# A change to a kernel

A Trainium2 kernel in Tile. Each change is traced through the code before it is run; then its result is given, and at the end why.

## The inputs

From the reference program:

~~~python
kernel_name = 'mk_seq_preln_d1_jaxref_r8_56d71a'
_drawn_inputs = setup_inputs
def setup_inputs(seed: int=0):
    np.random.seed(seed)
    _w = jnp.asarray
    def _L0_attn_setup():
        import math
        import jax, jax.numpy as jnp
        import numpy as np
        B, T, H = (2, 256, 128)
        NH, WINDOW = (16, 32)
        HD = H // NH
        key = jax.random.key(seed)
        ks = jax.random.split(key, 4)
        x = jax.random.normal(ks[0], (B, T, H), dtype=jnp.float32)
        W_qkv = jax.random.normal(ks[1], (H, 3 * H), dtype=jnp.float32) * (1.0 / math.sqrt(H))
        b_qkv = jnp.zeros((3 * H,), dtype=jnp.float32)
        W_out = jax.random.normal(ks[2], (H, H), dtype=jnp.float32) * (1.0 / math.sqrt(H))
        b_out = jnp.zeros((H,), dtype=jnp.float32)
        return {'x': x, 'W_qkv': W_qkv, 'b_qkv': b_qkv, 'W_out': W_out, 'b_out': b_out}
    _L0_attn_in = _L0_attn_setup()
    def _L0_ffn_setup():
        import jax, jax.numpy as jnp
        import numpy as np
        DIM = 128
        HID = 512
        E = 8
        TOPK = 2
        ALPHA = 2.0
        B, T = (1, 256)
        DOWN_SCALE = 0.01
        key = jax.random.key(seed)
        ks = jax.random.split(key, 8)
        s = 1.0 / np.sqrt(DIM)
        sh = 1.0 / np.sqrt(HID)
        return {'x': jax.random.normal(ks[0], (B, T, DIM), jnp.float32), 'w_router': jax.random.uniform(ks[1], (DIM, E), jnp.float32, -s, s), 'w_up': jax.random.uniform(ks[2], (E - 1, DIM, HID), jnp.float32, -s, s), 'w_gate': jax.random.uniform(ks[3], (E - 1, DIM, HID), jnp.float32, -s, s), 'w_down': jax.random.normal(ks[4], (E - 1, HID, DIM), jnp.float32) * DOWN_SCALE, 'ws_up': jax.random.uniform(ks[5], (DIM, HID), jnp.float32, -s, s), 'ws_gate': jax.random.uniform(ks[6], (DIM, HID), jnp.float32, -s, s), 'ws_down': jax.random.normal(ks[7], (HID, DIM), jnp.float32) * DOWN_SCALE}
    _L0_ffn_in = _L0_ffn_setup()
    _d = {'L0_attn_x': _L0_attn_in['x'], 'L0_attn_W_qkv': _L0_attn_in['W_qkv'], 'L0_attn_b_qkv': _L0_attn_in['b_qkv'], 'L0_attn_W_out': _L0_attn_in['W_out'], 'L0_attn_b_out': _L0_attn_in['b_out'], 'L0_ffn_w_router': _L0_ffn_in['w_router'], 'L0_ffn_w_up': _L0_ffn_in['w_up'], 'L0_ffn_w_gate': _L0_ffn_in['w_gate'], 'L0_ffn_w_down': _L0_ffn_in['w_down'], 'L0_ffn_ws_up': _L0_ffn_in['ws_up'], 'L0_ffn_ws_gate': _L0_ffn_in['ws_gate'], 'L0_ffn_ws_down': _L0_ffn_in['ws_down']}
    _x0 = _d['L0_attn_x']
    _d['L0_attn_x'] = jax.random.normal(jax.random.fold_in(jax.random.key(seed), 1), (8, 512, 128), dtype=_x0.dtype)
    del _x0
    return _d
def setup_inputs(seed=0):
    import zlib
    import numpy as np
    out = dict(_drawn_inputs(seed))
    spreads = {'L0_attn_b_qkv': (0.0, 0.1), 'L0_attn_b_out': (0.0, 0.1)}
    factors = {'L0_ffn_w_router': 3.015,
     'L0_ffn_w_up': 2.869,
     'L0_ffn_w_gate': 2.977,
     'L0_ffn_w_down': 2.875}
    for name, (base, spread) in spreads.items():
        noise = np.random.default_rng([zlib.crc32(name.encode()), seed]).standard_normal(out[name].shape)
        drawn = base * np.exp(spread * noise) if base else spread * noise
        out[name] = jnp.asarray(drawn.astype(out[name].dtype))
    for name, factor in factors.items():
        out[name] = (out[name] * factor).astype(out[name].dtype)
    return out
~~~

## The kernel

This version passes the check below.

~~~python
import math
from contextlib import ExitStack
import concourse.bass as bass
import concourse.tile as tile
from concourse import mybir
from concourse.bass import ds
from concourse.masks import make_identity
from concourse._compat import with_exitstack
F32 = mybir.dt.float32
F32R = mybir.dt.float32r
BF16 = mybir.dt.bfloat16
I32 = mybir.dt.int32
AF = mybir.ActivationFunctionType
ALU = mybir.AluOpType
AX = mybir.AxisListType
PSUM = bass.MemoryType.PSUM
DRAM = bass.MemoryType.DRAM
P = 128
NEG = -1.0e30
WARM = (10, 2, 4)
FILL = (0, 1, 1, 1, 1, 1, 1, 0, 2, 0, 1, 1, 0)
def attention(ctx, tc, ps, x, wpk_d, x2a, rows, x2nT, lg, ident, late_setup, filler, man):
    nc = tc.nc
    B, T, D = x.shape
    TH = 256
    HB = T // TH
    NT2 = TH // P
    NQ = TH // 32
    NH = B * HB
    NU = NH * 4
    KC = TH + 32
    SC = 1.0 / math.sqrt(8.0)
    with ExitStack() as c:
        w1 = c.enter_context(tc.tile_pool(name="a_w1", bufs=1))
        w2 = c.enter_context(tc.tile_pool(name="a_w2", bufs=2))
        w3 = c.enter_context(tc.tile_pool(name="a_w3", bufs=3))
        dp = c.enter_context(tc.tile_pool(name="a_dp", bufs=3, space=DRAM))
        dp1 = c.enter_context(tc.tile_pool(name="a_dp1", bufs=1, space=DRAM))
        st = {}
        nhalf = w1.tile([P, NT2], F32, name="nhalf")
        wpk = w1.tile([P, wpk_d.shape[1]], F32, name="wpk")
        wqkv, wout, bo, wr, bqk = (
            wpk[:, 0:384], wpk[:, 384:512], wpk[:, 512:640], wpk[:, 640:648], wpk[:, 648:651]
        )
        qb_t = [w1.tile([P, 2, 4, 4, TH], BF16, name=f"qbd{i}") for i in range(2)]
        kb_t = [w1.tile([P, 2, 4, KC], BF16, name=f"kb{i}") for i in range(2)]
        vs_t = [w1.tile([P, NT2, 288], F32, name=f"vs{i}") for i in range(2)]
        v2_t = [w1.tile([P, NQ * 144 + 56], F32, name=f"v2{i}") for i in range(2)]
        vd_t = [dp1.tile([T + 32, 288], F32, name=f"vd{i}") for i in range(3)]
        mk = w1.tile([P, 96], BF16, name="mk")
        def xslice(H):
            return x2a[:, NT2 * H : NT2 * H + NT2, :]
        def load_x(H):
            b, hf = divmod(H, HB)
            nc.sync.dma_start(xslice(H), x[b, TH * hf : TH * hf + TH].rearrange("(t p) d -> p t d", p=P))
        def ln_stats(src, H, tag, fast=False):
            st_ = w2.tile([P, NT2, 6], F32, tag=f"st{tag}", name=f"st{tag}_{H}")
            mv = w2.tile([P, NT2, 2], F32, tag=f"mv{tag}", name=f"mv{tag}_{H}")
            ve = w2.tile([P, NT2], F32, tag=f"ve{tag}", name=f"ve{tag}_{H}")
            rs = w2.tile([P, NT2], F32, tag=f"rs{tag}", name=f"rs{tag}_{H}")
            for t in range(NT2):
                nc.vector.bn_stats(st_[:, t, :], src[:, t])
            for t in range(NT2):
                nc.vector.bn_aggr(mv[:, t, :], st_[:, t, :])
            (nc.vector if fast else nc.gpsimd).tensor_scalar(ve, mv[:, :, 1], 1e-5, None, op0=ALU.add)
            nc.gpsimd.tensor_tensor(rs, ve, nhalf, op=ALU.pow)
            st["ln", tag, H] = mv, rs
        def ln_norm(src, dst, H, tag):
            mv, rs = st.pop(("ln", tag, H))
            for t in range(NT2):
                if t % 2 == 0 or H < 3:
                    nc.vector.tensor_scalar(
                        dst[:, t], src[:, t], mv[:, t, 0:1], rs[:, t : t + 1], op0=ALU.subtract, op1=ALU.mult
                    )
                    continue
                nm = w2.tile([P, 1], F32, tag=f"nm{tag}", name=f"nm{tag}_{H}")
                nc.vector.scalar_tensor_tensor(nm, mv[:, t, 0:1], -1.0, rs[:, t : t + 1], op0=ALU.mult, op1=ALU.mult)
                nc.scalar.activation(dst[:, t], src[:, t], AF.Identity, bias=nm, scale=rs[:, t : t + 1])
        def prep_n(H):
            xn = w2.tile([P, NT2, D], F32, tag="xn", name=f"xn{H}")
            ln_norm(xslice(H), xn, H, "a")
            st["xn", H] = xn
        def prep_b(H):
            xn = st.pop(("xn", H))
            pt = ps.tile([P, 512], F32, tag="m", bufs=2, name=f"pxT{H}")
            for t in range(NT2):
                nc.tensor.transpose(pt[:, P * t : P * t + P], xn[:, t], ident)
            xT = w2.tile([P, TH], F32, tag="xT", name=f"xT{H}")
            nc.scalar.copy(xT, pt[:, :TH])
            st["xT", H] = xT
            st["qk", H] = w2.tile([P, 2, 4, TH], BF16, tag="qk", name=f"qk{H}")
            st["d", H, 0] = dp.tile([2, P, 3, TH], BF16, tag="qd", name=f"qd{H}")
            if H % HB == 0:
                st["kd", H // HB] = dp.tile([2, P, 3, T], BF16, tag="kd", name=f"kd{H}")
            st["d", H, 1] = st["kd", H // HB][:, :, :, TH * (H % HB) : TH * (H % HB) + TH]
        def prep_c(H, w):
            pq = ps.tile([P, 512], F32, tag="m", bufs=2, name=f"pq{H}_{w}")[:, :TH]
            nc.tensor.matmul(pq, wqkv[:, P * w : P * w + P], st["xT", H], start=True, stop=True)
            p3 = st["qk", H][:, w]
            hi = p3[:, 2 * w]
            rm = w2.tile([P, TH], F32, tag="rm", name=f"rm{H}_{w}")
            ro = rm
            if w == 0:
                hi, ro, pq = (
                    hi.rearrange("p (q n) -> p n q", q=32),
                    rm.rearrange("p (q n) -> p n q", q=32),
                    pq.rearrange("p (n q) -> p n q", q=32),
                )
            nc.scalar.activation(hi, pq, AF.Identity, bias=bqk[:, w : w + 1])
            st["c", H, w] = (ro, pq, hi, rm)
        def prep_s(H, *ws, fast=False):
            r = []
            for w in ws:
                ro, pq, hi, rm = st.pop(("c", H, w))
                nc.vector.scalar_tensor_tensor(ro, pq, bqk[:, w : w + 1], hi, op0=ALU.add, op1=ALU.subtract)
                p3 = st["qk", H][:, w]
                h, h2, m, l = (p3[:, k] for k in ((0, 1, 2, 3), (2, 3, 1, 0))[w])
                (nc.scalar.copy if fast else nc.gpsimd.tensor_copy)(m, rm)
                r.append((rm, h, h2, m, l))
            for rm, h, h2, m, l in r:
                nc.vector.tensor_copy(h2, h)
            for rm, h, h2, m, l in r:
                (nc.vector if fast else nc.gpsimd).tensor_sub(l, rm, m)
        def write_qk(H, w):
            for k in (1, 0):
                o = k if w else 1 - k
                nc.sync.dma_start(st["d", H, w][k], st["qk", H][:, w, o : o + 3])
        def prep_d(H):
            xT = st.pop(("xT", H))
            pv = ps.tile([P, 512], F32, tag="m", bufs=2, name=f"pv{H}")
            for t in range(NT2):
                nc.tensor.matmul(
                    pv[:, P * t : P * t + P], xT[:, P * t : P * t + P], wqkv[:, 2 * P : 3 * P],
                    start=True, stop=True,
                )
            for g2 in range(2):
                nc.scalar.copy(
                    vs_t[H % 2].rearrange("p t (a gp b h e) -> p a b t gp h e", a=2, gp=2, b=2, e=9)[:, g2, g2][
                        :, :, :, :, 0:8
                    ],
                    pv[:, : P * NT2].rearrange("p (t gp b h e) -> p b t gp h e", t=NT2, gp=2, b=2, e=8)[:, g2],
                )
        def write_v(H):
            b, hf = divmod(H, HB)
            nc.sync.dma_start(
                vd_t[b % 3][32 + TH * hf : 32 + TH * hf + TH, :].rearrange("(t p) e -> p t e", p=P), vs_t[H % 2]
            )
        def load_k(H):
            b, hf = divmod(H, HB)
            src = st["kd", b].rearrange("c (g r) s t -> (r s) (c g) t", g=4)
            o = 0 if hf else 32
            nc.sync.dma_start(
                kb_t[H % 2][0:96].rearrange("p c g t -> p (c g) t")[:, :, o:KC],
                src[:, :, TH * hf + o - 32 : TH * hf + TH],
            )
        def load_q(H):
            qb = qb_t[H % 2]
            for h4 in range(4):
                nc.sync.dma_start(
                    qb[24 * h4 : 24 * h4 + 24].rearrange("p c g h t -> p (c g) h t")[:, :, h4, :],
                    st["d", H, 0].rearrange("c (g h d) s t -> h (d s) (c g) t", g=4, h=4)[h4],
                )
        def load_v(H):
            b, hf = divmod(H, HB)
            vd = vd_t[b % 3]
            for g2 in range(2):
                src = bass.AP(
                    tensor=vd.tensor,
                    offset=vd.offset + TH * hf * 288 + g2 * 144,
                    ap=[[288, 64], [32 * 288, NQ], [1, 144]],
                )
                nc.sync.dma_start(
                    v2_t[H % 2][64 * g2 : 64 * g2 + 64, : 144 * NQ].rearrange("p (n e) -> p n e", e=144), src
                )
        def scores(i):
            H, n = divmod(i, 4)
            qb, kb = qb_t[H % 2], kb_t[H % 2]
            psc = ps.tile([P, 2, 4, 64], F32, tag="s", bufs=2, name=f"ps{i}")
            for j in range(2):
                tq = 2 * n + j
                for g in range(4):
                    for cc in range(2):
                        r = P if cc == j else 96
                        nc.tensor.matmul(
                            psc[:, j, g, :],
                            qb[0:r, cc, g].rearrange("p h (q n) -> p n (h q)", q=32)[:, tq],
                            kb[0:r, cc, g, 32 * tq : 32 * tq + 64],
                            start=cc == 0, stop=cc == 1,
                        )
            st["ps", i] = psc
        def softmax_a(i):
            pss = st.pop(("ps", i)).rearrange("p j g c -> p (j g) c")
            mx = w3.tile([P, 8], F32, tag="mx", name=f"mx{i}")
            nc.vector.tensor_reduce(mx, pss, axis=AX.X, op=ALU.max)
            st["mx", i] = pss, mx
        def softmax_s(i):
            pss, mx = st.pop(("mx", i))
            sm = w3.tile([P, 8, 64], F32, tag="sm", name=f"sm{i}")
            nc.vector.tensor_tensor(sm, pss, mx.unsqueeze(2).broadcast_to([P, 8, 64]), op=ALU.subtract)
            st["sm", i] = sm
        def softmax_b(i):
            pe = w3.tile([P, 512], F32, tag="pe", name=f"pe{i}")
            nc.scalar.activation(pe, st.pop(("sm", i)).rearrange("p s c -> p (s c)"), AF.Exp, scale=SC)
            st["pe", i] = pe
        def transp(i):
            pe = st.pop(("pe", i))
            ptp = ps.tile([P, 512], F32, tag="t", bufs=2, name=f"pt{i}")
            for k in range(4):
                nc.tensor.transpose(ptp[:, P * k : P * k + P], pe[:, P * k : P * k + P], ident)
            st["ptp", i] = ptp
        def transp_b(i):
            pT = w3.tile([P, 512], F32, tag="pT", name=f"pT{i}")
            nc.scalar.copy(pT, st.pop(("ptp", i)))
            st["pT", i] = pT
        def attv(i):
            H, n = divmod(i, 4)
            pT = st.pop(("pT", i))
            v2 = v2_t[H % 2]
            pa = ps.tile([P, 2, 2, P], F32, tag="v", bufs=1, name=f"pa{i}")
            for j in range(2):
                for gp in range(2):
                    k = 2 * j + gp
                    nc.tensor.matmul(
                        pa[:, j, gp],
                        pT[:, P * k : P * k + P],
                        v2[:, 144 * (2 * n + j) + 72 * gp : 144 * (2 * n + j) + 72 * gp + P],
                        start=True, stop=True,
                    )
            st["pa", i] = pa
        def attv_b(i):
            pa = st.pop(("pa", i))
            if i % 2 == 0:
                st["av", i // 2] = w3.tile([P, 2, 8, 9], F32, tag="av", name=f"av{i}")
            av = st["av", i // 2]
            for h4 in range(4):
                nc.scalar.copy(
                    av[32 * h4 : 32 * h4 + 32, i % 2].rearrange("p (a b) e -> p a b e", b=2),
                    pa[32 * h4 : 32 * h4 + 32, :, :, :72].rearrange("p j a (b h e) -> p (j a) b h e", b=2, e=9)[
                        :, :, :, h4
                    ],
                )
        def post_a(k):
            avs = st["av", k].rearrange("p u s e -> p (u s) e")
            rc = w3.tile([P, 16], F32, tag="rc", name=f"rc{k}")
            nc.vector.reciprocal(rc, avs[:, :, 8])
            ob = w3.tile([P, 128], F32, tag="ob", name=f"ob{k}")
            nc.gpsimd.tensor_tensor(
                ob.rearrange("p (s e) -> p s e", e=8), avs[:, :, 0:8],
                rc.unsqueeze(2).broadcast_to([P, 16, 8]), op=ALU.mult,
            )
            st["ob", k] = ob
        def post_b(k):
            oT = w3.tile([P, 128], F32, tag="oT", name=f"oT{k}")
            nc.vector.transpose(oT, st.pop(("ob", k)))
            st["oT", k] = oT
        def post_c(k):
            po = ps.tile([P, 512], F32, tag="o", bufs=1, name=f"po{k}")
            nc.tensor.matmul(po[:, :D], st.pop(("oT", k)), wout, start=True, stop=True)
            st["po", k] = po
        def post_d(k):
            nc.vector.tensor_add(x2a[:, k], x2a[:, k], st.pop(("po", k))[:, :D])
        def add_bo(H):
            nc.gpsimd.tensor_add(xslice(H), xslice(H), bo.unsqueeze(1).broadcast_to([P, NT2, D]))
        def rsl(H):
            return rows[:, NT2 * H : NT2 * H + NT2, 0:D]
        def router(H):
            pt = ps.tile([P, 512], F32, tag="o", bufs=1, name=f"pyT{H}")
            for t in range(NT2):
                nc.tensor.transpose(pt[:, P * t : P * t + P], rsl(H)[:, t], ident)
            nc.scalar.copy(x2nT[:, TH * H : TH * H + TH], pt[:, :TH])
        def router_b(H):
            pl = ps.tile([P, 512], F32, tag="o", bufs=1, name=f"pl{H}")
            for t in range(NT2):
                k = NT2 * H + t
                nc.tensor.matmul(pl[:, 8 * t : 8 * t + 8], x2nT[:, P * k : P * k + P], wr, start=True, stop=True)
            nc.scalar.copy(
                lg[:, NT2 * H : NT2 * H + NT2, :], pl[:, : 8 * NT2].rearrange("p (t e) -> p t e", e=8)
            )
        def setup_k(i):
            k = kb_t[i]
            for cc in range(2):
                m = k[96:128, cc]
                nc.vector.tensor_copy(
                    m[:, :, :TH].rearrange("p g (n q) -> p g n q", q=64),
                    mk[96:128, 32 * cc : 32 * cc + 64].unsqueeze(1).unsqueeze(1).broadcast_to([32, 4, TH // 64, 64]),
                )
                nc.vector.tensor_copy(
                    m[:, :, TH:KC], mk[96:128, 32 * cc : 32 * cc + 32].unsqueeze(1).broadcast_to([32, 4, 32])
                )
            if i == 0:
                nc.vector.memset(k[0:96].rearrange("p c g t -> p (c g) t")[:, :, 0:32], 0.0)
                nc.vector.memset(k[96:128, 0, :, 0:32], NEG)
        def zero_q(i, cc):
            nc.gpsimd.memset(qb_t[i][0:96, cc].bitcast(F32), 0.0)
        def ones_v(i):
            for g2 in range(2):
                nc.gpsimd.memset(
                    vs_t[i].rearrange("p t (a gp b h e) -> p a b t gp h e", a=2, gp=2, b=2, e=9)[:, g2, g2][
                        :, :, :, :, 8:9
                    ],
                    1.0,
                )
        man1 = ExitStack()
        man1.enter_context(tc.manual_schedule())
        load_x(0)
        nc.sync.dma_start(wpk, wpk_d)
        load_x(1)
        nc.vector.memset(nhalf, -0.5)
        mkf = w1.tile([P, 64], F32, name="mkf")
        nc.vector.memset(mkf[96:128], 0.0)
        nc.vector.memset(vs_t[0], 0.0)
        pw = ps.tile([P, 512], F32, tag="s", bufs=2, name="warm")
        def warm(n):
            for k in range(n):
                nc.tensor.matmul(
                    pw, nc.const_aps.tensor(1.0, [P, P], BF16), nc.const_aps.tensor(1.0, [P, 512], BF16),
                    start=True, stop=True,
                )
        warm(WARM[0])
        make_identity(nc, ident)
        prv, own = mkf[96:128, 0:32], mkf[96:128, 32:64]
        nc.gpsimd.affine_select(prv, prv, pattern=[[1, 32]], base=0, channel_multiplier=-1, compare_op=ALU.is_gt, fill=NEG)
        nc.gpsimd.affine_select(own, own, pattern=[[-1, 32]], base=0, channel_multiplier=1, compare_op=ALU.is_ge, fill=NEG)
        nc.scalar.copy(
            qb_t[0][96:128, 0, 0].rearrange("p h (q n) -> p h q n", q=32),
            ident[96:128, 96:128].unsqueeze(1).unsqueeze(3).broadcast_to([32, 4, 32, NQ]),
        )
        nc.scalar.copy(
            qb_t[0][0:96, 1].rearrange("p g h t -> p (g h t)").bitcast(F32), nc.const_aps.tensor(0.0, [96, 8 * TH], F32)
        )
        for i in range(3):
            nc.sync.dma_start(vd_t[i][0:32, :], vs_t[0][0:32, 0, :])
        qi = qb_t[0][96:128, 0, 0].rearrange("p h t -> p (h t)").unsqueeze(1)
        nc.sync.dma_start(
            qb_t[0][96:128].rearrange("p c g h t -> p (c g) (h t)")[:, 1:8], qi.broadcast_to([32, 7, 4 * TH])
        )
        nc.sync.dma_start(
            qb_t[1][96:128].rearrange("p c g h t -> p (c g) (h t)"), qi.broadcast_to([32, 8, 4 * TH])
        )
        load_x(2)
        load_x(3)
        nc.vector.tensor_copy(mk[96:128, 0:64], mkf[96:128])
        nc.vector.tensor_copy(mk[96:128, 64:96], prv)
        ln_stats(xslice(0), 0, "a", True)
        prep_n(0)
        prep_b(0)
        bvb = w1.tile([P, P], F32, name="bvb")
        nc.vector.tensor_copy(bvb, bqk[:, 2:3].broadcast_to([P, P]))
        ln_stats(xslice(1), 1, "a", True)
        prep_n(1)
        prep_c(0, 0)
        prep_c(0, 1)
        zero_q(0, 0)
        prep_s(0, 0, 1, fast=True)
        write_qk(0, 0)
        write_qk(0, 1)
        ln_stats(xslice(2), 2, "a", True)
        ones_v(0)
        prep_b(1)
        prep_d(0)
        pb = ps.tile([P, 512], F32, tag="o", bufs=1, name="pb")
        nc.tensor.matmul(pb[:, :D], bvb, wout, start=True, stop=True)
        nc.vector.tensor_add(bo, bo, pb[:, :D])
        prep_c(1, 1)
        prep_c(1, 0)
        prep_n(2)
        load_q(0)
        load_k(0)
        prep_s(1, 1, 0, fast=True)
        prep_b(2)
        setup_k(0)
        nc.vector.memset(vs_t[1], 0.0)
        ones_v(1)
        zero_q(1, 0)
        zero_q(1, 1)
        write_qk(1, 1)
        write_qk(1, 0)
        prep_d(1)
        prep_c(2, 1)
        prep_c(2, 0)
        write_v(0)
        load_k(1)
        load_q(1)
        load_v(0)
        write_v(1)
        warm(WARM[1])
        setup_k(1)
        for v in v2_t:
            nc.vector.memset(v[:, NQ * 144 :], 0.0)
        warm(WARM[2])
        def ok(H):
            return 0 <= H < NH
        def even(i, d):
            return i >= d and (i - d) % 2 == 0 and (i - d) // 2 < 2 * NH
        for i in range(NU + len(FILL)):
            H, n = divmod(i, 4)
            if i == NU:
                man1.close()
                man.enter_context(tc.manual_schedule(engines={mybir.EngineType.PE}))
            if 0 <= i - 4 < NU:
                attv_b(i - 4)
            if 0 <= i - 1 < NU:
                softmax_b(i - 1)
            if 0 <= i - 2 < NU:
                transp(i - 2)
                transp_b(i - 2)
            if i < NU:
                scores(i)
            if even(i, 8):
                post_d((i - 8) // 2)
            if n in (2, 3) and ok(H + 2):
                prep_s(H + 2, 3 - n)
            if n == 0 and ok(H + 4):
                load_x(H + 4)
            if n == 1 and ok(H + 3):
                ln_stats(xslice(H + 3), H + 3, "a")
            if n == 0 and ok(H - 3):
                ln_stats(xslice(H - 3), H - 3, "b")
            if n == 0 and H and ok(H + 2):
                prep_b(H + 2)
            if n in (1, 2) and H and ok(H + 2):
                prep_c(H + 2, 2 - n)
            if n == 3 and ok(H + 2):
                prep_d(H + 2)
            if n == 2 and ok(H - 3):
                router(H - 3)
            if n == 0 and ok(H - 4):
                router_b(H - 4)
            if n == 3 and ok(H + 3):
                prep_n(H + 3)
            if n == 1 and ok(H - 3):
                ln_norm(xslice(H - 3), rsl(H - 3), H - 3, "b")
            if n == 3 and ok(H + 2):
                write_qk(H + 2, 1)
            if n == 0 and H and ok(H + 1):
                write_qk(H + 1, 0)
                write_v(H + 1)
                load_k(H + 1)
            if n == 1 and H and ok(H + 1):
                load_q(H + 1)
            if n == 3 and ok(H + 1):
                load_v(H + 1)
            if n == 1 and ok(H):
                add_bo(H)
            if i < NU:
                softmax_a(i)
            if even(i, 6):
                post_a((i - 6) // 2)
            if even(i, 7):
                post_b((i - 7) // 2)
            if i < NU:
                softmax_s(i)
            if 0 <= i - 3 < NU:
                attv(i - 3)
            if even(i, 7):
                post_c((i - 7) // 2)
            if i >= NU:
                filler(FILL[i - NU])
            if i >= 13 and i % 4 == 1:
                late_setup((i - 13) // 4)
SL = 256
HL = 128
def ffn(ctx, tc, ps, sh, x2a, rows, x2nT, lg, ident, xs_d, w_ug, w_down, out, NT, NH):
    nc = tc.nc
    D = 128
    NB = NT // P
    U32 = mybir.dt.uint32
    NE = w_ug.shape[0]
    NF = max((NT + (HL - 1) * (NE - j) - j) // SL for j in range(NE + 1))
    NS = NF + NE
    split, filler, sg_t, man, shs = sh
    with ExitStack() as c:
        w1 = c.enter_context(tc.tile_pool(name="b_w1", bufs=1))
        w2 = c.enter_context(tc.tile_pool(name="b_w2", bufs=2))
        w3 = c.enter_context(tc.tile_pool(name="b_w3", bufs=3))
        w6 = c.enter_context(tc.tile_pool(name="b_w6", bufs=6))
        S3 = [P, NB, 8]
        k8 = w1.tile([P, 8], F32, name="k8")
        nc.gpsimd.iota(k8, pattern=[[-1, 8]], base=8, channel_multiplier=0, allow_small_or_imprecise_dtypes=True)
        sid = w1.tile([P, NS], F32, name="sid")
        for o, n in ((0, NF), (NF, NE)):
            nc.gpsimd.iota(
                sid[:, o : o + n], pattern=[[1, n]], base=0, channel_multiplier=0, allow_small_or_imprecise_dtypes=True
            )
        pid = w1.tile([P, 1], F32, name="pid")
        nc.gpsimd.iota(pid, pattern=[[0, 1]], base=0, channel_multiplier=1, allow_small_or_imprecise_dtypes=True)
        uo = w1.tile([P, 2, P], BF16, name="uo")
        uof = w1.tile([P, P], F32, name="uof")
        nc.vector.memset(uof, 1.0)
        nc.vector.tensor_copy(uo[:, 1], uof)
        nc.gpsimd.affine_select(uof, uof, pattern=[[1, P]], base=0, channel_multiplier=-1, compare_op=ALU.is_gt, fill=0.0)
        nc.vector.tensor_copy(uo[:, 0], uof)
        smk = w1.tile([P, 8, NB], F32, name="smk")
        nc.vector.memset(smk, 1.0)
        nc.vector.memset(smk[:, :, 0:1], 0.0)
        def t3(n):
            return w1.tile(S3, F32, name=n)
        mx = w1.tile([P, NB], F32, name="r_mx")
        nc.vector.tensor_reduce(mx, lg, axis=AX.X, op=ALU.max)
        filler(3)
        ex = t3("r_ex")
        nc.vector.tensor_tensor(ex, lg, mx.unsqueeze(2).broadcast_to(S3), op=ALU.subtract)
        with tc.issue_after(shs["silu"].ins):
            nc.scalar.activation(ex.rearrange("p b e -> p (b e)"), ex.rearrange("p b e -> p (b e)"), AF.Exp)
        me = w1.tile([P, NB], F32, name="r_me")
        nc.vector.tensor_reduce(me, ex, axis=AX.X, op=ALU.max)
        oh = t3("r_oh")
        nc.vector.tensor_tensor(oh, ex, me.unsqueeze(2).broadcast_to(S3), op=ALU.is_ge)
        nc.vector.tensor_tensor(oh, oh, k8.unsqueeze(1).broadcast_to(S3), op=ALU.mult)
        km = w1.tile([P, NB], F32, name="r_km")
        nc.vector.tensor_reduce(km, oh, axis=AX.X, op=ALU.max)
        nc.vector.tensor_tensor(oh, oh, km.unsqueeze(2).broadcast_to(S3), op=ALU.is_equal)
        ohb = w1.tile(S3, BF16, name="r_ohb")
        nc.vector.tensor_copy(ohb, oh)
        filler(5)
        pr = ps.tile([P, 2, NB * 8], F32, tag="o", bufs=1, name="pr")
        for i in range(2):
            nc.tensor.matmul(
                pr[:, i], uo[:, i], ohb.rearrange("p b e -> p (b e)"), start=True, stop=True
            )
        tot = w1.tile([P, 8, NB], F32, name="r_tot")
        nc.vector.tensor_copy(tot, pr[:, 1].rearrange("p (b e) -> p e b", e=8))
        inc = w1.tile([P, 8, NB], F32, name="r_inc")
        nc.vector.tensor_tensor_scan(
            inc.rearrange("p e b -> p (e b)"), smk.rearrange("p e b -> p (e b)"), tot.rearrange("p e b -> p (e b)"),
            0.0, op0=ALU.mult, op1=ALU.add,
        )
        one8 = w1.tile([P, 8], F32, name="r_one8")
        nc.vector.memset(one8, 1.0)
        def blocks(n, sc, of):
            i = w1.tile([P, 8], I32, name=f"r_{n}i")
            nc.vector.tensor_scalar(i, inc[:, :, NB - 1], sc, of, op0=ALU.mult, op1=ALU.add)
            f = w1.tile([P, 8], F32, name=f"r_{n}f")
            nc.vector.tensor_copy(f, i)
            return f
        def sums(n, f):
            u = w1.tile([P, 8], F32, name=f"r_{n}u")
            nc.vector.tensor_tensor_scan(u, one8, f, 0.0, op0=ALU.mult, op1=ALU.add)
            return u
        hf = blocks("h", 1.0 / HL, 0.5 - 0.5 / HL)
        pf = blocks("p", 1.0 / SL, -0.5 / SL)
        hu = sums("h", hf)
        base = w1.tile([P, 8], F32, name="r_base")
        nc.vector.tensor_sub(base, hu, hf)
        nc.vector.memset(base[:, 7:8], float(NH))
        tin = w1.tile([P, 8, NB], F32, name="r_tin")
        nc.vector.tensor_sub(tin, inc, tot)
        off = w1.tile([P, 8, NB], F32, name="r_off")
        nc.vector.scalar_tensor_tensor(
            off, base.unsqueeze(2).broadcast_to([P, 8, NB]), float(HL), tin, op0=ALU.mult, op1=ALU.add
        )
        ps3 = t3("r_ps3")
        nc.vector.tensor_tensor(
            ps3, pr[:, 0].rearrange("p (b e) -> p b e", e=8), off.rearrange("p e b -> p b e"), op=ALU.add
        )
        nc.vector.tensor_mul(ps3, ps3, oh)
        posf = w1.tile([P, NB], F32, name="r_posf")
        nc.vector.tensor_reduce(posf, ps3, axis=AX.X, op=ALU.add)
        pos = w1.tile([P, NB], U32, name="r_pos")
        last = nc.vector.tensor_copy(pos, posf)
        sm = w1.tile([P, NB], F32, name="r_sm")
        nc.vector.tensor_reduce(sm, ex, axis=AX.X, op=ALU.add)
        nc.vector.reciprocal(sm, sm)
        nc.vector.scalar_tensor_tensor(rows[:, :, D + 1], me, 2.0, sm, op0=ALU.mult, op1=ALU.mult)
        sc = []
        for k in range(NB):
            i = nc.gpsimd.indirect_dma_start(
                xs_d, bass.IndirectOffsetOnAxis(ap=pos[:, k : k + 1], axis=0), rows[:, k, :], None,
                bounds_check=NH * HL - 1, oob_is_err=False,
            )
            for j in sc:
                tc.declare_no_dep(i.ins, j.ins, reason="distinct rows")
            sc.append(i)
        of = w1.tile([P, 8], F32, name="r_of")
        nc.vector.scalar_tensor_tensor(of, pf, -2.0, hf, op0=ALU.mult, op1=ALU.add)
        pu, ou = sums("p", pf), sums("o", of)
        npu = w1.tile([P, 2], I32, name="r_npu")
        nc.vector.tensor_copy(npu[:, 0:1], pu[:, 6:7])
        nc.vector.tensor_copy(npu[:, 1:2], ou[:, 6:7])
        nc.vector.tensor_scalar(of, of, float(HL), None, op0=ALU.mult)
        nc.vector.tensor_scalar(pf, pf, float(SL), None, op0=ALU.mult)
        cmp = w1.tile([P, NS, 7], F32, name="r_cmp")
        sta = w1.tile([P, NS], F32, name="r_sta")
        nc.vector.tensor_scalar(sta[:, 0:NF], sid[:, 0:NF], float(SL), None, op0=ALU.mult)
        nc.vector.tensor_scalar(sta[:, NF:], sid[:, NF:], float(HL), pf[:, 0:1], op0=ALU.mult, op1=ALU.add)
        for o, n, t in ((0, NF, pu), (NF, NE, ou)):
            nc.vector.tensor_tensor(
                cmp[:, o : o + n], sid[:, o : o + n].unsqueeze(2).broadcast_to([P, n, 7]),
                t[:, 0:7].unsqueeze(1).broadcast_to([P, n, 7]), op=ALU.is_ge,
            )
        eidf = w1.tile([P, NS], F32, name="r_eidf")
        nc.vector.tensor_reduce(eidf, cmp[:, :, 0:6], axis=AX.X, op=ALU.add)
        eid = w1.tile([P, NS], I32, name="r_eid")
        nc.vector.tensor_copy(eid, eidf)
        wix = w1.tile([P, NS], U32, name="r_wix")
        nc.vector.tensor_scalar(eidf, eidf, float(P), pid, op0=ALU.mult, op1=ALU.add)
        nc.vector.tensor_copy(wix, eidf)
        for o, n, w in ((0, NF, of[:, 0:7]), (NF, NE, pf[:, 1:8])):
            nc.vector.tensor_mul(cmp[:, o : o + n], cmp[:, o : o + n], w.unsqueeze(1).broadcast_to([P, n, 7]))
        stf = w1.tile([P, NS], F32, name="r_stf")
        nc.vector.tensor_reduce(stf, cmp, axis=AX.X, op=ALU.add)
        nc.vector.tensor_add(stf, stf, sta)
        sti = w1.tile([P, NS], I32, name="r_sti")
        nc.vector.tensor_scalar(sti, stf, float((NH - 2) * HL), None, op0=ALU.min)
        filler(1 << 20)
        man.close()
        wd = w1.tile([P, NE, 4, D], F32, name="wd")
        for e in range(NE):
            nc.sync.dma_start(wd[:, e], w_down[e].rearrange("(c p) d -> p c d", p=P))
        wrow = w_ug.rearrange("e p i n -> (e p) (i n)")
        scat = []
        st = {}
        NT2 = SL // P
        def rows_of(s):
            return SL if s < NF else HL
        def sl_load(s):
            xs = w6.tile([P, NT2, 132], F32, tag="xs", name=f"xs{s}")
            r = nc.sync.value_load(sti[0:1, s : s + 1], min_val=0, max_val=(NH - 2) * HL)
            n = rows_of(s)
            nc.sync.dma_start(xs[:, 0 : n // P], xs_d[ds(r, n), :].rearrange("(t p) c -> p t c", p=P))
            st["xs", s] = xs
        def sl_gather(s):
            wf = w3.tile([P, 2 * 512], F32, tag="wf", name=f"wf{s}")
            nc.gpsimd.indirect_dma_start(
                wf, None, wrow, bass.IndirectOffsetOnAxis(ap=wix[:, s : s + 1], axis=0),
                bounds_check=NE * P - 1, oob_is_err=False,
            )
            st["wf", s] = wf
        def sl_split(s):
            if rows_of(s) == HL:
                return
            wf = st.pop(("wf", s))
            wh = w2.tile([P, 2, 2 * 512], F32R, tag="wh", name=f"wh{s}")
            nc.scalar.copy(wh[:, 0], wf)
            nc.vector.tensor_sub(wh[:, 1], wf, wh[:, 0].bitcast(F32))
            st["wh", s] = wh
        def sl_x(s):
            xs = st["xs", s]
            pt = ps.tile([P, SL], F32, tag="o", bufs=1, name=f"sx{s}")
            n = rows_of(s)
            for t in range(n // P):
                nc.tensor.transpose(pt[:, P * t : P * t + P], xs[:, t, 0:D], ident)
            if n == HL:
                xf = w3.tile([P, HL], F32, tag="xsf", name=f"xsf{s}")
                nc.scalar.copy(xf, pt[:, 0:HL])
                st["xh", s] = xf
                return
            xh = w3.tile([P, 2, SL], F32R, tag="xsh", name=f"xsh{s}")
            nc.scalar.copy(xh[:, 0], pt)
            nc.vector.tensor_sub(xh[:, 1], pt, xh[:, 0].bitcast(F32))
            st["xh", s] = xh
        def sl_up(s, q):
            n = rows_of(s)
            xh = st["xh", s]
            w = st["wf", s] if n == HL else st["wh", s]
            if q == 0:
                st["hT", s] = w3.tile([P, 4, SL], F32, tag="ehT", name=f"ehT{s}")
            pu = []
            for i in (1, 0):
                p = ps.tile([P, 2, SL], F32, tag="ms"[q], bufs=2, name=f"eu{s}_{q}_{i}")
                for c in range(2):
                    o = 512 * i + P * (2 * q + c)
                    if n == HL:
                        nc.tensor.matmul(p[:, c, 0:HL], w[:, o : o + P], xh, start=True, stop=True)
                        continue
                    for k, (a, d) in enumerate(((0, 0), (0, 1), (1, 0))):
                        nc.tensor.matmul(p[:, c], w[:, a, o : o + P], xh[:, d], start=k == 0, stop=k == 2)
                pu.append(p[:, :, 0:n])
            sg = sg_t(f"e{s}_{q}").rearrange("p (c n) -> p c n", c=2)[:, :, 0:n]
            nc.scalar.activation(sg, pu[0], AF.Silu)
            nc.vector.tensor_mul(st["hT", s][:, 2 * q : 2 * q + 2, 0:n], pu[1], sg)
        def sl_down(s):
            xs, hT = st.pop(("xs", s)), st.pop(("hT", s))
            ev = nc.tensor.value_load(eid[0:1, s : s + 1], min_val=0, max_val=NE - 1)
            yo = w3.tile([P, NT2, D], F32, tag="yo", name=f"yo{s}")
            for t in range(rows_of(s) // P):
                py = ps.tile([P, D], F32, tag="vt"[t], bufs=t + 1, name=f"ey{s}_{t}")
                for k in range(4):
                    nc.tensor.matmul(
                        py, hT[:, k, P * t : P * t + P], wd[:, ds(ev, 1), k, :].rearrange("p o n -> p (o n)"),
                        start=k == 0, stop=k == 3,
                    )
                nc.vector.tensor_scalar(yo[:, t], py, xs[:, t, D + 1 : D + 2], None, op0=ALU.mult)
                o = nc.gpsimd.indirect_dma_start(
                    out, bass.IndirectOffsetOnAxis(ap=xs[:, t, D : D + 1].bitcast(U32), axis=0), yo[:, t], None,
                    bounds_check=NT - 1, oob_is_err=False, compute_op=ALU.add,
                )
                for j in scat:
                    tc.declare_no_dep(o.ins, j.ins, reason="distinct rows")
                scat.append(o)
        def slots(q):
            LA = 3
            for s in q[:LA]:
                sl_load(s)
                sl_gather(s)
            sl_split(q[0])
            with tc.manual_schedule(engines={mybir.EngineType.PE}):
                sl_x(q[0])
                for i in range(len(q) + 1):
                    for s in q[i + LA : i + LA + 1]:
                        sl_load(s)
                        sl_gather(s)
                    nxt = q[i + 1 : i + 2]
                    for s in nxt:
                        sl_split(s)
                    for s in q[i : i + 1]:
                        sl_up(s, 0)
                    for s in nxt:
                        sl_x(s)
                    for s in q[i : i + 1]:
                        sl_up(s, 1)
                    if i > 0:
                        sl_down(q[i - 1])
        F0, O0 = NT // SL - 2, NE // 2
        full, odd = (nc.values_load(npu[0:1, i : i + 1], min_val=0, max_val=m) for i, m in ((0, NF), (1, NE)))
        slots([*range(F0), *range(NF, NF + O0)])
        for cnt, lo, hi, o in ((full, F0, F0 + 1, 0), (full, F0 + 1, NF, 0), (odd, O0, NE, NF)):
            with tc.If(cnt > lo):
                slots([*range(o + lo, o + hi)])
@with_exitstack
def tile_block(
    ctx: ExitStack,
    tc: tile.TileContext,
    x, wpk, w_ug, w_down, ws_ug, ws_down,
    out,
):
    nc = tc.nc
    B, T, D = x.shape
    NT = B * T
    NH = (NT + w_ug.shape[0] * (HL - 1)) // HL + 2
    cp = ctx.enter_context(tc.tile_pool(name="cp", bufs=1))
    dr = ctx.enter_context(tc.tile_pool(name="dr", bufs=1, space=DRAM))
    ident = cp.tile([P, P], F32, name="ident")
    x2a = cp.tile([P, NT // P, D], F32, name="x2a")
    rows = cp.tile([P, NT // P, 132], F32, name="rows")
    x2nT = cp.tile([P, NT], F32, name="x2nT")
    lg = cp.tile([P, NT // P, 8], F32, name="lg")
    z = cp.tile([P, 132], F32, name="z")
    xs_d = dr.tile([NH * HL, 132], F32, name="xs_d")
    ps = ctx.enter_context(tc.tile_pool(name="ps", bufs=1, space=PSUM))
    shp = ctx.enter_context(tc.tile_pool(name="shp", bufs=1))
    wsh = shp.tile([P, 2, 2, 512], F32R, name="wsh")
    wsd = shp.tile([P, 4, D], F32, name="wsd")
    def sg_t(n):
        return shp.tile([P, 512], F32, tag="sg", bufs=3, name=f"sg{n}")
    def xh_t(b):
        return shp.tile([P, 2, 512], F32R, tag="xh", bufs=2, name=f"xh{b}")
    def hT_t(b):
        return shp.tile([P, 4, 512], F32, tag="hT", bufs=2, name=f"hT{b}")
    def split(src, hi, lo, k):
        (nc.scalar.copy if k % 2 == 0 else nc.gpsimd.tensor_copy)(hi, src)
        nc.vector.tensor_sub(lo, src, hi.bitcast(F32))
    shs = {}
    outf = out.rearrange("b t d -> (b t) d")
    def sh_split(b):
        xh = xh_t(b)
        split(x2nT[:, 512 * b : 512 * b + 512], xh[:, 0], xh[:, 1], 0)
        hT = hT_t(b)
        return xh, hT
    def sh_hidden(b, hc, xh, hT):
        pu = []
        for i in (1, 0):
            p = ps.tile([P, 512], F32, tag="ms"[hc % 2], bufs=2, name=f"su{b}_{hc}_{i}")
            for k, (a, d) in enumerate(((0, 0), (0, 1), (1, 0))):
                nc.tensor.matmul(
                    p, wsh[:, i, a, P * hc : P * hc + P], xh[:, d], start=k == 0, stop=k == 2
                )
            pu.append(p)
        sg = sg_t(f"{b}_{hc}")
        shs["silu"] = nc.scalar.activation(sg, pu[0], AF.Silu)
        nc.vector.tensor_mul(hT[:, hc], pu[1], sg)
    def sh_down(b, hT, t):
        if t == 0:
            shs["py"] = ps.tile([P, 4, D], F32, tag="v", bufs=1, name=f"sy{b}")
        py = shs["py"]
        for hc in range(4):
            nc.tensor.matmul(
                py[:, t], hT[:, hc, P * t : P * t + P], wsd[:, hc], start=hc == 0, stop=hc == 3
            )
        if t < 3:
            return
        nc.vector.tensor_add(x2a[:, 4 * b : 4 * b + 4], x2a[:, 4 * b : 4 * b + 4], py)
        nc.sync.dma_start(
            outf[512 * b : 512 * b + 512].rearrange("(t p) d -> p t d", p=P), x2a[:, 4 * b : 4 * b + 4]
        )
    def chunks():
        prev = None
        nbk = NT // 512
        for b in range(nbk + 1):
            cur = (b,) + sh_split(b) if b < nbk else None
            if cur:
                sh_hidden(b, 0, *cur[1:])
                yield
            if prev:
                for t in range(4):
                    sh_down(prev[0], prev[2], t)
                    yield
            if cur:
                for hc in range(1, 4):
                    sh_hidden(b, hc, *cur[1:])
                    yield
            prev = cur
    gen = chunks()
    def filler(n):
        for _ in range(n):
            if next(gen, 0) == 0:
                return
    NXC = 8
    def late_setup(k):
        if k == 0:
            nc.vector.memset(z, 0.0)
            nc.gpsimd.iota(z[:, D : D + 1].bitcast(I32), pattern=[[0, 1]], base=1 << 20, channel_multiplier=0)
            nc.gpsimd.iota(rows[:, :, D : D + 1].bitcast(I32), pattern=[[P, NT // P], [0, 1]], base=0, channel_multiplier=1)
            nc.vector.memset(rows[:, :, D + 2 :], 0.0)
            for i in range(2):
                shs[i] = sg_t(f"w{i}")
                nc.sync.dma_start(shs[i], ws_ug[:, i])
            nc.sync.dma_start(wsd, ws_down.rearrange("(c p) d -> p c d", p=P))
        elif k <= NXC:
            nb = NH * HL // P
            o, e = nb * (k - 1) // NXC, nb * k // NXC
            nc.sync.dma_start(
                xs_d[P * o : P * e].rearrange("(s p) c -> p s c", p=P), z.unsqueeze(1).broadcast_to([P, e - o, 132])
            )
            if k < 3:
                nc.scalar.copy(wsh[:, k - 1, 0], shs[k - 1])
            elif k < 5:
                nc.vector.tensor_sub(wsh[:, k - 3, 1], shs[k - 3], wsh[:, k - 3, 0].bitcast(F32))
    man = ExitStack()
    attention(ctx, tc, ps, x, wpk, x2a, rows, x2nT, lg, ident, late_setup, filler, man)
    ffn(
        ctx, tc, ps, (split, filler, sg_t, man, shs), x2a, rows, x2nT, lg, ident, xs_d,
        w_ug, w_down, out.rearrange("b t d -> (b t) d"), NT, NH,
    )
def layout(i):
    import numpy as np
    def perm(w):
        return w.reshape((4, 4, 8) + w.shape[1:]).swapaxes(0, 1).reshape(w.shape)
    i = {k.split("_", 2)[2]: np.asarray(v) for k, v in i.items()}
    bq, bk, bv = i["b_qkv"].reshape(3, 128)
    wpk = np.concatenate(
        [
            i["W_qkv"], perm(i["W_out"]), np.broadcast_to(i["b_out"], (128, 128)), i["w_router"],
            np.stack([bq, bk, perm(bv)], axis=1),
        ],
        axis=1,
    )
    return {
        "x": i["x"], "wpk": wpk, "w_ug": np.stack([i["w_up"], i["w_gate"]], axis=2), "w_down": i["w_down"],
        "ws_ug": np.stack([i["ws_up"], i["ws_gate"]], axis=1), "ws_down": i["ws_down"],
    }
_OUTS = [((8, 512, 128), "float32")]
def kernel(**inputs):
    import numpy as _np
    import concourse.bacc as _bacc
    import concourse.tile as _tile
    from concourse import mybir as _mybir
    from concourse.bass_utils import run_bass_kernel_spmd as _run
    nc = _bacc.Bacc("TRN2", target_bir_lowering=False, num_devices=1)
    arrays, args = {}, []
    for name, a in layout(inputs).items():
        a = _np.ascontiguousarray(a)
        arrays[f"in_{name}_dram"] = a
        args.append(nc.dram_tensor(f"in_{name}_dram", a.shape, _mybir.dt.from_np(a.dtype), kind="ExternalInput").ap())
    for i, (shape, dtype) in enumerate(_OUTS):
        dt = _mybir.dt.from_np(_np.dtype(dtype))
        args.append(nc.dram_tensor(f"out_{i}_dram", shape, dt, kind="ExternalOutput").ap())
    with _tile.TileContext(nc, schedule_with_timeline_sim=True) as tc:
        tile_block(tc, *args)
    r = _run(nc, [arrays], core_ids=[0])
    got = tuple(r.results[0][f"out_{i}_dram"] for i in range(len(_OUTS)))
    return got[0]
~~~

## The check

Each version is built for the chip and then run in the instruction-level simulator with its race detector on. The run must end, and the outputs must be finite and agree with the reference within bounds. A version can fail by a data race, a semaphore race, a deadlock, NaN or inf, wrong values, a read of memory that it has not written, or a refusal by the build. The simulator fills memory that was never written with NaN and refuses most reads of bytes that still belong to an earlier tile. Tile gives a tile its slot at its first write; tiles of one tag take their slots in the order in which the code first writes them, while other ready work may be reordered; a deadlock over slots is found when the kernel is built.

## Change 1, to the kernel above

~~~diff
--- before.py
+++ after.py
@@ -17,7 +17,7 @@
 DRAM = bass.MemoryType.DRAM
 P = 128
 NEG = -1.0e30
-WARM = (10, 2, 4)
+WARM = (10, 4, 6, 3)
 FILL = (0, 1, 1, 1, 1, 1, 1, 0, 2, 0, 1, 1, 0)
 def attention(ctx, tc, ps, x, wpk_d, x2a, rows, x2nT, lg, ident, late_setup, filler, man):
     nc = tc.nc
@@ -341,6 +341,9 @@
         load_x(3)
         nc.vector.tensor_copy(mk[96:128, 0:64], mkf[96:128])
         nc.vector.tensor_copy(mk[96:128, 64:96], prv)
+        nc.vector.memset(vs_t[1], 0.0)
+        ones_v(0)
+        ones_v(1)
         ln_stats(xslice(0), 0, "a", True)
         prep_n(0)
         prep_b(0)
@@ -355,7 +358,6 @@
         write_qk(0, 0)
         write_qk(0, 1)
         ln_stats(xslice(2), 2, "a", True)
-        ones_v(0)
         prep_b(1)
         prep_d(0)
         pb = ps.tile([P, 512], F32, tag="o", bufs=1, name="pb")
@@ -363,14 +365,13 @@
         nc.vector.tensor_add(bo, bo, pb[:, :D])
         prep_c(1, 1)
         prep_c(1, 0)
+        warm(WARM[1])
         prep_n(2)
         load_q(0)
         load_k(0)
         prep_s(1, 1, 0, fast=True)
         prep_b(2)
         setup_k(0)
-        nc.vector.memset(vs_t[1], 0.0)
-        ones_v(1)
         zero_q(1, 0)
         zero_q(1, 1)
         write_qk(1, 1)
@@ -383,7 +384,6 @@
         load_q(1)
         load_v(0)
         write_v(1)
-        warm(WARM[1])
         setup_k(1)
         for v in v2_t:
             nc.vector.memset(v[:, NQ * 144 :], 0.0)
@@ -406,6 +406,8 @@
                 transp_b(i - 2)
             if i < NU:
                 scores(i)
+            if i < 3:
+                warm(WARM[3])
             if even(i, 8):
                 post_d((i - 8) // 2)
             if n in (2, 3) and ok(H + 2):
~~~

### Trace

1. Hunks in order.
 - `WARM` grows to `(10, 4, 6, 3)`: matmul counts on the PSUM tile `pw`, tag "s", bufs=2.
 - `memset(vs_t[1])`, `ones_v(0)` and `ones_v(1)` move ahead of `ln_stats(xslice(0), ...)`. They touch the two `vs` buffers.
 - `ones_v(0)` leaves its place after `ln_stats(xslice(2), ...)`.
 - `warm(WARM[1])` moves from after `write_v(1)` to after `prep_c(1, 0)`, and the old `vs_t[1]` lines go.
 - The main loop gains `if i < 3: warm(WARM[3])` after `scores(i)`, again on `pw`, tag "s".

2. Indices and names. `WARM[3]` is 3 and exists. `WARM[2]` is still read and is now 6. `warm` and `pw` are locals of `attention`, so the loop sees them. Each warm matmul writes 512 fp32 columns, which is 2048 bytes and exactly one bank, with bf16 constants of [128,128] and [128,512]. These are the operands of the earlier warms, and the shape is legal.

3. Does `ones_v(0)` now reach `vs_t[0]` before its zeros are copied out? The DMAs `vd_t[i][0:32, :] <- vs_t[0][0:32, 0, :]` sit in the loop `for i in range(3)`, written before the `qb_t` DMAs, `load_x(2)` and the `mk` copies. The moved `ones_v(0)` follows them. It is a write after a read across engines, and Tile records that dependency and emits the wait. The halo rows of `vd` therefore stay zero, ones column included.

4. Can that new GpSimd wait close a loop? The three DMAs need only `memset(vs_t[0])`. Ahead of them on the sync queue are `load_x(0)`, the `wpk` load and `load_x(1)`, with no GpSimd result among their inputs. GpSimd has already issued `make_identity` and both `affine_select`s, so the ScalarE copy into `qb_t[0]` and the `mk` copies have what they need. The `pow` of `ln_stats(0)` is delayed, not blocked.

5. `vs_t[1]`: zeros by VectorE, then ones in column 8 by `ones_v(1)`, then `prep_d(1)` writes columns 0:8, then `write_v(1)` reads. The order of these four is unchanged. The unfilled 72-column parts selected by `[:, g2, g2]` keep the memset zeros. For `vs_t[0]`, memset, ones and `prep_d(0)` also keep their order. No first write is lost.

6. Moved `warm(WARM[1])`: PE runs it after `prep_c(1,0)`. `pw` was first written by `warm(10)`, so it holds a slot of "s", call it S0. No other "s" tile is written before `scores(0)`. `prep_b(2)` uses tag "m", so the move only delays it.

7. Loop warms and slots: can scores still get banks?
 - Trip i=0: `scores(0)` takes S1, then three warms write S0.
 - `pw` now has accessors at i=1 and i=2, so its release comes after the i=2 warms.
 - Trip i=1: `scores(1)` needs an "s" slot while S0 is held. If slots were handed out in strict rotation, it would want S0, whose release is behind it on PE, and that would be a cycle.
 - Tile allocates from a free pool, and each release depends on all accessors of its own tile. The release of `ps0` needs only `softmax_a(0)` and `softmax_s(0)`, both VectorE and both written in trip 0. S1 returns, and `scores(1)` takes S1.

8. Middle and last trips. Trip i=2: `transp(0)` uses tag "t", then `scores(2)` waits for `softmax_s(1)`, written at i=1. The VectorE work ahead of it is `ln_stats(xslice(3), ...)` and `softmax_a(1)`. The former needs the x load already queued, and the latter needs `scores(1)`. Neither needs a later PE instruction. After `scores(2)` come the last three warms, and S0 becomes free. Trip i=3: `scores(3)` finds S0, and normal two-bank rotation resumes. At i=4 and later the guard is false.

9. Bank safety. While warms write S0, VectorE reads S1, which is a different bank because live tiles never share one. When `scores(3)` takes S0, the previous writer is also PE, and MATMULs complete in program order. Every warm has `start=True`, and the first write of each psc region comes with `start=cc == 0`. The eight groups in a psc bank run one after another: a group finishes both its matmuls before the next `start` clears the bits, so no partial sum is lost. Nothing reads `pw`, so the ones-product cannot leak into a result.

10. The moved VectorE memset and GpSimd ones share no bytes with layer-norm tiles. No tile is added, so SBUF and PSUM totals stay the same.

11. Weighing. The riskiest new access is the warm on `pw` at i=1 and i=2, which pins one of two "s" banks. It closes through `softmax_s(i)` preceding `scores(i+1)` in program order, so the other bank comes back from the free pool. What remains is the chance that the builder insists on rotation, which would be a build-time deadlock. The halo zeros are closed by the DMA loop preceding `ones_v(0)`. The forecast is a pass, with less overlap in the first three trips.

Verdict before the run: it passes the check (chance of passing: 79 in 100).

### Result

The version passed the check.

## Why change 1 passed

A near version read memory that it had not written, or went out of bounds:

~~~text
RuntimeError: Attempt to read data for sbuf tensor vs1_95 (id: 21) accessed memory that's partially uninitialized
~~~

From that version to this one:

~~~diff
--- before.py
+++ after.py
@@ -18,5 +18,5 @@
 P = 128
 NEG = -1.0e30
-WARM = (10, 2, 4)
+WARM = (10, 4, 6, 3)
 FILL = (0, 1, 1, 1, 1, 1, 1, 0, 2, 0, 1, 1, 0)
 def attention(ctx, tc, ps, x, wpk_d, x2a, rows, x2nT, lg, ident, late_setup, filler, man):
@@ -342,4 +342,7 @@
         nc.vector.tensor_copy(mk[96:128, 0:64], mkf[96:128])
         nc.vector.tensor_copy(mk[96:128, 64:96], prv)
+        nc.vector.memset(vs_t[1], 0.0)
+        ones_v(0)
+        ones_v(1)
         ln_stats(xslice(0), 0, "a", True)
         prep_n(0)
@@ -404,4 +407,6 @@
             if i < NU:
                 scores(i)
+            if i < 3:
+                warm(WARM[3])
             if even(i, 8):
                 post_d((i - 8) // 2)
~~~

The easiest break is in `vs_t[1]`. `write_v(1)` sends the whole tile, [P, 2, 288], to `vd_t`. `prep_d(1)` fills only `[:, g2, g2]` with `0:8`, that is 128 of the 288 columns of each row block. `ones_v(1)` adds 16. The remaining 144, the blocks with unequal `a` and `b`, are written only by `nc.vector.memset(vs_t[1], 0.0)`. The change moves that line and `ones_v(1)` before `ln_stats(xslice(0), 0, "a", True)`. They still precede `prep_d(1)` and `write_v(1)`, in the same order, and Tile adds the waits.

The near version has none of the three added lines, so 160 of the 288 columns were unwritten. The message names `vs1_95` as partially uninitialized. The read is likely the DMA of `write_v(1)`, the first read of the tile in the code.

`vs_t[0]` also keeps its order: memset, the `vd_t[i][0:32, :]` copies, then `ones_v(0)`.

The added warms keep `pw` in one of the two "s" banks through trip 2. `softmax_s(i)` stands before `scores(i+1)`, so the other bank returns each trip. The rule on unwritten bytes comes from the message. The slot reasoning comes from the code and Tile's free pool.

On a chip. No chip run of this version is shown, and a pass in the simulator leaves that open.

The trace in hindsight. The forecast was right. Step 5 decided the buffer question and steps 7 and 8 the slot question.

Step 5 is false in "The unfilled 72-column parts selected by `[:, g2, g2]`". The selected blocks are the filled ones. The zeros stay in the unselected blocks, four of 36 columns (4 heads of 9), 144 in all.

Step 11 ranks the warms on `pw` as the riskiest access. The near run shows that the initialisation of `vs_t[1]` was at least as exposed.

The pass settles the doubt in steps 7 and 11 about strict rotation: the builder found no slot deadlock with `pw` held through trip 2.

To carry over. When initialising writes of a padded buffer are moved, count which columns the later partial writes leave out, and check that a full memset still precedes them and the whole-tile DMA. When a long-lived tile gains uses inside a loop, check that the tag's other slot is released by work written before the next request.
